# A change to a kernel

A Trainium2 kernel in raw Bass. Each change is traced through the code before it is run; then its result is given, and at the end why.

## The inputs

From the reference program:

~~~python
kernel_name = 'mk_hybrid_d1_jaxref_r8_8b4b0c'
~~~

The reference program's inputs, by name, type and shape:

~~~text
L0_attn_a_query: float32 [4, 512, 256]
L0_attn_a_key: float32 [2, 256, 256]
L0_attn_a_value: float32 [2, 256, 256]
L0_attn_a_Wqkv: float32 [768, 256]
L0_attn_a_Wproj: float32 [256, 256]
L0_attn_a_bproj: float32 [256]
L0_attn_b_Wq: float32 [256, 2048]
L0_attn_b_Wk: float32 [256, 2048]
L0_attn_b_Wv: float32 [256, 2048]
L0_attn_b_Wb: float32 [256, 16]
L0_attn_b_bb: float32 [16]
L0_attn_b_Wg: float32 [256, 2048]
L0_attn_b_Wo: float32 [2048, 256]
L0_attn_b_qconv_w: float32 [2048, 4]
L0_attn_b_qconv_b: float32 [2048]
L0_attn_b_kconv_w: float32 [2048, 4]
L0_attn_b_kconv_b: float32 [2048]
L0_attn_b_qn_w: float32 [128]
L0_attn_b_qn_b: float32 [128]
L0_attn_b_kn_w: float32 [128]
L0_attn_b_kn_b: float32 [128]
L0_ffn_w1: float32 [256, 256]
L0_ffn_w3: float32 [256, 256]
L0_ffn_w2: float32 [256, 256]
L0_ffn_wr: float32 [8, 256]
~~~

## The kernel

This version passes the check below. Parts that the changes do not touch are left out, as marked.

~~~python
# ... lines 1 to 5 stand in the diff
F32R = mybir.dt.float32r
ALU = mybir.AluOpType
ACT = mybir.ActivationFunctionType
AX = mybir.AxisListType
P = 128
EPS = 1e-5
NB, SEQ, D = 4, 512, 256
KD = D // P
NT = NB * SEQ // P
TPB = SEQ // P
NH, HN = 16, 16
SLOT = 32
HPG = P // HN
STACK = 3 * HN
# ... lines 20 to 29 stand in the diff
        return ctx.enter_context(nc.sbuf_tensor(f"ln_{name}_{tag}", shape, F32))
    stats = sb("stats", [P, tiles, 6])
    mean_var = sb("mean_var", [P, tiles, 2])
    var_eps = sb("var_eps", [P, tiles])
# ... lines 34 to 36 left out
    stats_done, aggregated, half_set, eps_added, rstd_ready, normed, transposed, hi_done, lo_done = (
        semaphore(f"ln_{s}_{tag}") for s in ("stats_done", "aggregated", "half_set", "eps_added", "rstd_ready",
                                             "normed", "transposed", "hi_done", "lo_done"))
    def statistics(dve, g):
        for n in range(g * group, (g + 1) * group):
            dve.bn_stats(stats[:, n, :], x_tok[:, n, :]).then_inc(stats_done, 1)
# ... lines 43 to 45 left out
    def constants(pool):
        pool.memset(minus_half[:], -0.5).then_inc(half_set, 1)
        pool.wait_ge(half_set, 1)
    def deviations(pool, g):
        c = slice(g * group, (g + 1) * group)
        pool.wait_ge(aggregated, (g + 1) * group)
        pool.tensor_scalar(var_eps[:, c], mean_var[:, c, 1], EPS, None, ALU.add).then_inc(eps_added, 1)
        pool.wait_ge(eps_added, g + 1)
        pool.tensor_tensor(rstd[:, c], var_eps[:, c], minus_half[:], ALU.pow).then_inc(rstd_ready, 1)
    def normalise(dve, g):
# ... lines 56 to 58 left out
        for t in range(group):
            n = g * group + t
            dve.tensor_scalar(xn[:, g % 2, t, :], x_tok[:, n, :], mean_var[:, n, 0:1], rstd[:, n:n + 1],
                              ALU.subtract, ALU.mult).then_inc(normed, 1)
    def transpose(pe, g):
        pe.wait_ge(normed, (g + 1) * group)
        if g >= turns:
            pe.wait_ge(lo_done, KD * (g - turns + 1))
# ... lines 67 to 71 left out
    def high_parts(act, g):
        act.wait_ge(transposed, g + 1)
        for k in range(KD):
            act.activation(xn_hi[:, k, g * cols:(g + 1) * cols], xt[g % turns][k][:], ACT.Copy).then_inc(hi_done, 1)
    def low_parts(dve, g):
        for k in range(KD):
            dve.wait_ge(hi_done, g * KD + k + 1)
# ... lines 79 to 86 stand in the diff
        xt = [[ctx.enter_context(nc.psum_tensor(f"ln_xt{i}{k}_a", [P, SEQ], F32)) for k in range(KD)]
              for i in range(2)]
        ln = layer_norm(nc, ctx, semaphore, "a", x_tok, ident, xn_hi, xn_lo, xt, NT, TPB)
        x_loaded = [semaphore(f"x_loaded{b}") for b in range(NB)]
        w_loaded, ident_zero, ident_ready, set_up, w_hi_ready, w_lo_ready = (semaphore(n) for n in (
            "w_loaded", "ident_zero", "ident_ready", "set_up", "w_hi_ready", "w_lo_ready"))
        block = ctx.enter_context(nc.Block())
        @block.sync
        def _(sp):
# ... lines 96 to 98 left out
            for dst, src in loads:
                sp.dma_start(dst, src).then_inc(w_loaded, 16)
            sp.wait_ge(w_loaded, 16 * len(loads))
        @block.gpsimd
        def _(pool):
            pool.memset(ident[:], 0.0).then_inc(ident_zero, 1)
# ... lines 105 to 117 left out
        def _(dve):
# ... lines 119 to 127 left out
            dve.wait_ge(w_hi_ready, 1)
            dve.tensor_tensor(w_lo[:], w_raw, f32(w_hi[:]), ALU.subtract).then_inc(w_lo_ready, 1)
# ... lines 130 to 136 left out
        def _(act):
            for g in range(NB):
                ln.high_parts(act, g)
                if g == 1:
                    act.wait_ge(w_loaded, 16 * len(loads))
                    act.activation(w_hi[:], w_raw, ACT.Copy).then_inc(w_hi_ready, 1)
def softmax_attention(nc, semaphore, w_hi, w_lo, k_stack, v_tok, bias_rows, x_tok, xn_hi, xn_lo, ident, ctx_tok):
# ... lines 144 to 149 left out
    with ExitStack() as ctx:
        def sb(name, shape, dt=F32):
            return ctx.enter_context(nc.sbuf_tensor(name, shape, dt))
        def psum(name, shape):
            return ctx.enter_context(nc.psum_tensor(name, shape, F32))
        def sem(name):
            return semaphore(name)
# ... lines 157 to 170 left out
        bias_added = sem("a_bias_added")
        proj_done = sem("a_proj_done")
        dense_hi_done = sem("a_dense_hi_done")
        dense_lo_done = sem("a_dense_lo_done")
        stacked = [[sem(f"a_stacked{i}{q}") for q in range(quads)] for i in range(2)]
        v_done = sem("a_v_done")
        v_copied = sem("a_v_copied")
        scores_done = sem("a_scores_done")
        max_done = sem("a_max_done")
        max_t_done = sem("a_max_t_done")
        max_hi_done = sem("a_max_hi_done")
        max_lo_done = sem("a_max_lo_done")
        max_rows = [sem(f"a_max_rows{q}") for q in range(quads)]
        scores_t_done = sem("a_scores_t_done")
        probs_done = sem("a_probs_done")
        pv_done = sem("a_pv_done")
        ctx_copied = sem("a_ctx_copied")
        ctx_t_done = sem("a_ctx_t_done")
        rden_done = sem("a_rden_done")
        ctx_done = sem("a_ctx_done")
        block = ctx.enter_context(nc.Block())
        @block.sync
        def _(sp):
            def stack(g, quad):
                i, hs = g % 2, slice(quad * 4, quad * 4 + 4)
                rows = slice(quad * 4 * HN, (quad + 1) * 4 * HN)
                sp.wait_ge(dense_hi_done, 2 * g + 2)
                sp.wait_ge(dense_lo_done, 2 * g + 2)
                if g >= 2:
                    sp.wait_ge(scores_t_done, 2 * ((g - 2) * chunks + (quad + 1) * TPB))
                for dst, w, parts in ((q_stack[i], 0, (dense_hi, dense_lo, dense_hi)),
                                      (k_stack[i], 1, (dense_hi, dense_hi, dense_lo))):
                    for r, src in enumerate(parts):
                        sp.dma_start(f32(dst[r * HN:(r + 1) * HN, hs, :]),
                                     f32(src[rows, i, w, :])).then_inc(stacked[i][quad], 16)
            def rows(g, quad):
                i, hs = g % 2, slice(quad * 4, quad * 4 + 4)
                for r, src, done in ((STACK, max_hi, max_hi_done), (STACK + 1, max_lo, max_lo_done)):
                    sp.wait_ge(done, quads * g + quad + 1)
                    sp.dma_start(f32(q_stack[i][r:r + 1, hs, :]), f32(src[:, quad, :])).then_inc(max_rows[quad], 16)
# ... lines 211 to 222 left out
        def _(pool):
            pool.tensor_tensor(x_tok[:], x_tok[:], bias_rows[:].unsqueeze(1).to_broadcast([P, NT, D]),
                               ALU.add).then_inc(bias_added, 1)
        @block.tensor
        def _(pe):
# ... lines 228 to 247 left out
            def transpose_max(g, quad):
                pe.wait_ge(max_done, g * tiles_per_group + (quad + 1) * tiles_per_quad)
                js = slice(quad * tiles_per_quad, (quad + 1) * tiles_per_quad)
                pe.transpose(misc[0:tiles_per_quad, 0:P], neg_max[:, g % 2, js], ident[:]).then_inc(max_t_done, 1)
# ... lines 252 to 404 left out
        def _(dve):
# ... lines 406 to 422 left out
            def normalise(q):
# ... lines 424 to 448 left out
def project_context(nc, semaphore, w, ctx_tok, ident, x_tok):
    with ExitStack() as ctx:
# ... lines 451 to 454 left out
        turned_done, copied_act, copied_dve, acc_done, added = (
            semaphore(s) for s in ("p_turned_done", "p_copied_act", "p_copied_dve", "p_acc_done", "p_added"))
# ... lines 457 to 485 left out
        def _(act):
            for b in range(NB):
                act.wait_ge(turned_done, b + 1)
                if b >= 2:
                    act.wait_ge(acc_done, 2 * (b - 1))
                act.activation(ctx_t[:, b % 2, 0, :], turned[b % 2][0][:], ACT.Copy).then_inc(copied_act, 1)
        @block.vector
        def _(dve):
            def copy(b):
                dve.wait_ge(turned_done, b + 1)
# ... lines 496 to 499 left out
            for b in range(NB):
                if b + 1 < NB:
                    copy(b + 1)
                for half in range(2):
# ... lines 504 to 506 left out
                    dve.tensor_tensor(x_tok[:, t:t + 2, :], acc[n % 4][:], x_tok[:, t:t + 2, :],
                                      ALU.add).then_inc(added, 1)
def norm_and_ffn(nc, semaphore, tag, weights, xn_hi, xn_lo, ident, x_tok, ahead=None):
    w_in_raw, w_in_hi, w_in_lo, w3, w2 = weights
    with ExitStack() as ctx:
        def sb(name, shape, dt=F32):
            return ctx.enter_context(nc.sbuf_tensor(f"f_{name}_{tag}", shape, dt))
        def psum(name, shape):
            return ctx.enter_context(nc.psum_tensor(f"f_{name}_{tag}", shape, F32))
        def sem(name):
            return semaphore(f"f_{name}_{tag}")
# ... lines 518 to 522 left out
        masked = sb("masked", [P, NT, NE])
# ... lines 524 to 542 left out
        ln = layer_norm(nc, ctx, semaphore, tag, x_tok, ident, xn_hi, xn_lo, xt, NT, TPB)
# ... lines 544 to 546 left out
        (rank_set, w_hi_ready, w_lo_ready, router_done, router_read, logits_done, route,
         gap_ready, ratio_ready, gates_ready, up_done, up_read, mid_done, mid_read, acc_done,
         summed_ready, tail_done, tail_read, rows_done, rows_added) = (sem(n) for n in names)
# ... lines 550 to 564 left out
        def _(pe):
            def router(g):
                tok, j = slice(g * SEQ, (g + 1) * SEQ), 0
                pe.wait_ge(ln.lo_done, KD * (g + 1))
# ... lines 569 to 603 left out
            pe.wait_ge(w_hi_ready, 1)
            pe.wait_ge(w_lo_ready, 1)
# ... lines 606 to 636 left out
        def _(act):
            act.activation(w_in_hi[:], w_in_raw[:], ACT.Copy).then_inc(w_hi_ready, 1)
            ln.high_parts(act, 0)
            def copy_logits(g):
# ... lines 641 to 643 left out
                act.activation(logit_rows[:, g % 2, :], rows[:], ACT.Copy).then_inc(router_read, 1)
# ... lines 645 to 663 left out
        def _(dve):
            dve.wait_ge(w_hi_ready, 1)
            dve.tensor_tensor(w_in_lo[:], w_in_raw[:], f32(w_in_hi[:]), ALU.subtract).then_inc(w_lo_ready, 1)
# ... lines 667 to 678 left out
            step = 1
            wide = [P, NT, NE]
            for pick in range(2):
                src = logits if pick == 0 else masked
                dve.wait_ge(route, step)
                dve.tensor_reduce(top[:, pick, :], src[:], AX.X, ALU.max).then_inc(route, 1)
                dve.wait_ge(route, step + 1)
                dve.tensor_tensor(same[:], src[:], top[:, pick, :].unsqueeze(2).to_broadcast(wide),
                                  ALU.is_equal).then_inc(route, 1)
                dve.wait_ge(route, step + 2)
                dve.tensor_tensor(ranked[:], same[:], rank[:].unsqueeze(1).to_broadcast(wide),
                                  ALU.mult).then_inc(route, 1)
                dve.wait_ge(route, step + 3)
                dve.tensor_reduce(first[:, pick, :], ranked[:], AX.X, ALU.max).then_inc(route, 1)
                dve.wait_ge(route, step + 4)
# ... lines 694 to 696 left out
                if pick == 0:
                    dve.wait_ge(route, step)
                    dve.scalar_tensor_tensor(masked[:], chosen[:, 0, :, :], -3.0e38, logits[:],
                                             ALU.mult, ALU.add).then_inc(route, 1)
                    step += 1
            dve.wait_ge(route, step)
            dve.tensor_tensor(gap[:], top[:, 1, :], top[:, 0, :], ALU.subtract).then_inc(gap_ready, 1)
            dve.wait_ge(ratio_ready, 1)
            dve.tensor_scalar(total[:], ratio[:], 1.0, None, ALU.add).then_inc(route, 1)
            dve.wait_ge(route, step + 1)
            dve.reciprocal(weight[:, 0, :], total[:]).then_inc(route, 1)
            dve.wait_ge(route, step + 2)
            dve.tensor_tensor(weight[:, 1, :], ratio[:], weight[:, 0, :], ALU.mult).then_inc(route, 1)
            dve.wait_ge(route, step + 3)
            for pick in range(2):
                dve.tensor_tensor(gates[:, pick, :, :], chosen[:, pick, :, :],
                                  weight[:, pick, :].unsqueeze(2).to_broadcast(wide), ALU.mult).then_inc(route, 1)
            dve.wait_ge(route, step + 5)
            dve.tensor_tensor(gates[:, 2, :, :], gates[:, 0, :, :], gates[:, 1, :, :], ALU.add).then_inc(gates_ready, 1)
# ... lines 716 to 720 left out
            dve.tensor_tensor(x_tok[0:NE, 0, :], rows[:, 0:D], x_tok[0:NE, 0, :], ALU.add).then_inc(rows_added, 1)
def norm_and_decay(nc, semaphore, w_beta, bias, xn_hi, xn_lo, ident, x_tok, beta_tok, keep_rows):
    with ExitStack() as ctx:
        def sb(name, shape, dt=F32):
            return ctx.enter_context(nc.sbuf_tensor(f"d_{name}", shape, dt))
        def sem(name):
            return semaphore(f"d_{name}")
# ... lines 728 to 740 stand in the diff
        @block.sync
        def _(sp):
            for i, b in enumerate(order):
                sp.wait_ge(keep_done, i + 1)
                sp.dma_start(keep_rows[:, b, :], keep[:, b, :]).then_inc(written, 16)
# ... lines 746 to 751 stand in the diff
        def _(pe):
            def turn(i):
                pe.wait_ge(beta_done, i + 1)
                b = order[i]
                for t in range(TPB):
                    last = pe.transpose(turned[:, b * TPB + t, :], beta_rows[:, b, t * P:(t + 1) * P],
                                        ident[0:LH, 0:LH])
                last.then_inc(turned_done, 1)
            pe.wait_ge(w_hi_ready, 1)
            pe.wait_ge(w_lo_ready, 1)
            for i, b in enumerate(order):
                if b == 0:
                    pe.wait_ge(ln.lo_done, KD)
# ... lines 765 to 769 left out
                last.then_inc(z_done, 1)
# ... lines 771 to 776 left out
        def _(act):
            act.activation(w_hi[:], w_beta[:], ACT.Copy).then_inc(w_hi_ready, 1)
            for i, b in enumerate(order):
                act.wait_ge(z_done, i + 1)
                act.activation(beta_rows[:, b, :], z[b][:], ACT.Sigmoid, bias=bias[:]).then_inc(beta_done, 1)
                if i == 0:
                    ln.high_parts(act, 0)
        @block.vector
        def _(dve):
            dve.wait_ge(w_hi_ready, 1)
            dve.tensor_tensor(w_lo[:], w_beta[:], f32(w_hi[:]), ALU.subtract).then_inc(w_lo_ready, 1)
            ln.statistics(dve, 0)
            ln.normalise(dve, 0)
# ... lines 790 to 796 stand in the diff
    pool.tensor_scalar(w_hi[:, :, part, :], w_raw[:, :, part, :], 1.0, 0.0, ALU.mult, ALU.add).then_inc(hi_done, 1)
    pool.wait_ge(hi_done, count)
    pool.tensor_tensor(w_lo[:, :, part, :], w_raw[:, :, part, :], f32(w_hi[:, :, part, :]),
                       ALU.subtract).then_inc(ready, 1)
def first_head_weights(semaphore, w_raw, w_hi, w_lo, w_heads, others):
    loaded, constants_loaded, hi_done, ready = (semaphore(n) for n in (
        "first_loaded", "first_constants_loaded", "first_hi_done", "first_ready"))
    def load(sp):
        sp.dma_start(w_raw[:], w_heads[0]).then_inc(loaded, 16)
        for dst, src in others:
            sp.dma_start(dst, src).then_inc(constants_loaded, 16)
        sp.wait_ge(constants_loaded, 16 * len(others))
    def split(pool):
        pool.wait_ge(loaded, 16)
# ... lines 811 to 824 stand in the diff
        def psum(name, shape=(P, SEQ)):
            return ctx.enter_context(nc.psum_tensor(f"l_{name}", list(shape), F32))
        def sem(name):
            return semaphore(f"l_{name}")
        Q, K, G, V = range(4)
        w_raw, w_hi, w_lo = head_weights
# ... lines 831 to 837 stand in the diff
        scale = sb("scale", [P, 2, 2 * TPB])
# ... lines 839 to 844 stand in the diff
        values = sb("values", [P, 4, TPB, PAIR])
        gated = sb("gated", [P, 4, SEQ])
        proj_q, proj_k, proj_gv, turn_q, turn_k, score_a, score_b, outp = (psum(n) for n in (
            "proj_q", "proj_k", "proj_gv", "turn_q", "turn_k", "score_a", "score_b", "outp"))
        proj = (proj_q, proj_k)
        turn = (turn_q, turn_k)
        w_loaded, consts_set, w_hi_done, w_ready = (sem(n) for n in (
            "w_loaded", "consts_set", "w_hi_done", "w_ready"))
        keep_loaded = [sem(f"keep_loaded{i}") for i in range(4)]
        q_proj, k_proj, g_proj, v_proj = (sem(n) for n in ("q_proj", "k_proj", "g_proj", "v_proj"))
        q_tap, k_tap, q_step, k_step, q_conv, k_conv = (sem(n) for n in (
            "q_tap", "k_tap", "q_step", "k_step", "q_conv", "k_conv"))
        q_act, k_act, gate_act = (sem(n) for n in ("q_act", "k_act", "gate_act"))
# ... lines 858 to 865 stand in the diff
            (q_proj, k_proj), (q_tap, k_tap), (q_step, k_step), (q_conv, k_conv), (q_act, k_act))
        block = ctx.enter_context(nc.Block())
        def wait(eng, semaphore, count):
            if not isinstance(count, int) or count > 0:
                eng.wait_ge(semaphore, count)
# ... lines 871 to 876 stand in the diff
            for k in range(BODY):
                step(0, k, k)
            with eng.Fori(1, PAIRS) as pair:
                for k in range(BODY):
                    step(pair, k, pair * BODY + k)
            for k in range(lags):
                step(PAIRS, k, UNITS + k)
        @block.sync
# ... lines 885 to 893 stand in the diff
                    if not (isinstance(nxt, int) and nxt >= PAIRS):
                        sp.dma_start(w_raw[:], w_heads[bass.ds(nxt, 1)]).then_inc(w_loaded, 16)
            for k in range(BODY):
                step(0, k, k)
            with sp.Fori(1, PAIRS - 1) as pair:
                for k in range(BODY):
                    step(pair, k, pair * BODY + k)
# ... lines 901 to 903 left out
        def _(pool):
# ... lines 905 to 907 left out
            pool.tensor_copy(diag[:, 0:P], ident[:]).then_inc(consts_set, 1)
            def split_weights(pair, part):
                if part == Q:
                    wait(pool, w_loaded, 16 * pair)
                wait_apart(pool, (q_proj, k_proj, g_proj, v_proj)[part], BODY * pair)
                split_head_weights(pool, w_raw, w_hi, w_lo, part, w_hi_done, 4 * (pair - 1) + part + 1, w_ready)
            def scales(v, k, w):
# ... lines 915 to 917 left out
                wait(pool, norm_done[w], v - 1)
                pool.tensor_tensor(small[:, 1, tiles], st[:, :, 1], st[:, :, 4], ALU.subtract)
                pool.tensor_tensor(small[:, 2, tiles], st[:, :, 2], st[:, :, 5], ALU.add).then_inc(stat_step[w], 1)
# ... lines 921 to 923 left out
                pool.tensor_scalar(small[:, 4, tiles], small[:, 2, tiles], 1.0 / DK, EPS, ALU.mult,
                                   ALU.add).then_inc(stat_step[w], 1)
                wait(pool, stat_step[w], 4 * v + 2)
                pool.tensor_tensor(small[:, 6, tiles], small[:, 3, tiles], quarter[:, tiles],
                                   ALU.mult).then_inc(stat_step[w], 1)
                pool.tensor_scalar(small[:, 5, tiles], small[:, 0, tiles], -0.5, 0.0, ALU.mult, ALU.add)
                wait(pool, stat_step[w], 4 * v + 3)
                pool.tensor_tensor(small[:, 7, tiles], small[:, 6, tiles], small[:, 4, tiles],
                                   ALU.add).then_inc(stat_step[w], 1)
                wait(pool, stat_step[w], 4 * v + 4)
                pool.tensor_tensor(scale[:, i, tiles], small[:, 7, tiles], minus_half[:, tiles],
                                   ALU.pow).then_inc(scales_ready[w], 1)
# ... lines 936 to 946 stand in the diff
                    nxt = pair + 1
                    for part in (Q, K, G):
                        split_weights(nxt, part)
            for k in range(BODY):
                step(0, k, k)
            with pool.Fori(1, PAIRS - 1) as pair:
                for k in range(BODY):
                    step(pair, k, pair * BODY + k)
            for k in range(BODY):
# ... lines 956 to 965 stand in the diff
                b, e = k // 2, k % 2
                tok, ch, j = slice(b * SEQ, (b + 1) * SEQ), slice(e * DK, (e + 1) * DK), 0
                for kd in range(KD):
                    for lhs, rhs in split_passes(w_hi[:, kd, part, ch], w_lo[:, kd, part, ch],
                                                 xn_hi[:, kd, tok], xn_lo[:, kd, tok]):
# ... lines 971 to 973 left out
            def project_values(k):
                b, half = k // 2, k % 2
                for t in range(2):
                    n = b * TPB + half * 2 + t
                    tok, j = slice(n * P, (n + 1) * P), 0
                    for kd in range(KD):
                        for lhs, rhs in split_passes(xn_hi[:, kd, tok], xn_lo[:, kd, tok],
                                                     w_hi[:, kd, V, :], w_lo[:, kd, V, :]):
                            last = pe.matmul(proj_gv[:, t * PAIR:(t + 1) * PAIR], lhs, rhs,
                                             start=(j == 0), stop=(j == 3 * KD - 1))
                            j += 1
# ... lines 985 to 991 stand in the diff
                for t in range(TPB):
                    last = pe.transpose(turn[w][:, t * P:(t + 1) * P], conv[:, w, k % 2, t * P:(t + 1) * P], ident[:])
                last.then_inc(turned[w], 1)
            def turn_back(v, w):
                wait(pe, norm_done[w], v + 1)
                for t in range(TPB):
                    last = pe.transpose(turn[w][:, t * P:(t + 1) * P], normed[:, w, t, :], ident[:])
                last.then_inc(returned[w], 1)
            def step(pair, k, u):
                if has(u, 1):
                    for w in range(2):
                        turn_tokens(u - 1, (k - 1) % BODY, w)
                if has(u, 2):
# ... lines 1005 to 1024 stand in the diff
                    wait(pe, values_done, u)
                    project(proj_gv, G, k).then_inc(g_proj, 1)
                if has(u, 1):
                    turn_back(u - 1, 0)
# ... lines 1029 to 1049 stand in the diff
                    wait(pe, gated_done, min(v + 2, UNITS) if isinstance(v, int) else v + 2)
                    wait(pe, added, v)
                    head = 2 * (pair if k >= 4 else pair - 1)
                    for t in range(2):
                        for e in range(2):
                            tok = slice((half * 2 + t) * P, (half * 2 + t + 1) * P)
                            last = pe.matmul(outp[:, t * D:(t + 1) * D], gated[:, (2 * w + e) % 4, tok],
# ... lines 1057 to 1062 left out
        def _(act):
            def tap(pair, k, u, w):
# ... lines 1065 to 1067 left out
                act.activation(conv[:, w, m, :], proj[w][:], ACT.Copy,
                               scale=par[:, h, (w + 1) * TAPS - 1:(w + 1) * TAPS]).then_inc(tap_sem[w], 1)
            def silu(pair, k, u, w):
                h, m = 2 * pair + k % 2, k % 2
                wait_apart(act, conv_sem[w], u + 1)
                act.activation(conv[:, w, m, :], conv[:, w, m, :], ACT.Silu,
                               bias=par[:, h, 2 * TAPS + w:2 * TAPS + w + 1]).then_inc(act_sem[w], 1)
            def normalise(v, k, w):
# ... lines 1076 to 1081 stand in the diff
                                          scale=scale[:, m, j:j + 1], bias=shift[:, m, j:j + 1])
                last.then_inc(norm_done[w], 1)
# ... lines 1084 to 1090 stand in the diff
                before = (u - 1, (k - 1) % BODY)
                if has(u, 0):
# ... lines 1093 to 1098 stand in the diff
                    normalise(*before, 1)
                if has(u, 0):
                    wait(act, g_proj, u + 1)
# ... lines 1102 to 1104 left out
                if has(u, 1):
                    norm_affine(*before, 0)
                if has(u, 0):
# ... lines 1108 to 1114 stand in the diff
                h, m = 2 * pair + k % 2, k % 2
                if s == 1:
                    wait(dve, tap_sem[w], u + 1)
# ... lines 1118 to 1120 left out
                ins = dve.scalar_tensor_tensor(conv[:, w, m, s:], proj[w][:, 0:SEQ - s], par[:, h, tap:tap + 1],
                                               conv[:, w, m, s:], ALU.mult, ALU.add)
                ins.then_inc(conv_sem[w] if s == TAPS - 1 else step_sem[w], 1)
            def mask(score, v, k, at, n):
# ... lines 1125 to 1131 stand in the diff
                if has(u, 1):
                    v, m = u - 1, (k - 1) % 2
                    for w in range(2):
# ... lines 1135 to 1139 left out
                if has(u, 2):
                    v = u - 2
                    wait(dve, decay_done, v + 1)
                    wait(dve, read_out, v - 1)
# ... lines 1144 to 1166 stand in the diff
                if has(u, 3):
                    v, r = u - 3, (k - 3) % 4
                    wait(dve, read_out, v + 1)
                    wait(dve, gate_act, v + 1)
                    wait(dve, out_done, v - 2 - (k - 3) % 2)
                    dve.tensor_tensor(gated[:, r, :], outp[:], gate[:, r, :], ALU.mult).then_inc(gated_done, 1)
                if has(u, 1):
                    scan((k - 1) % 4, [1, 2, 3]).then_inc(decay_done, 1)
                if has(u, 0):
# ... lines 1176 to 1178 left out
                    wait(dve, read_out, u - half - 6)
                    dve.tensor_tensor(
# ... lines 1181 to 1183 left out
                        ALU.mult).then_inc(values_done, 1)
                if has(u, 4):
                    v, kk = u - 4, (k - 4) % BODY
# ... lines 1187 to 1189 left out
                    dve.tensor_tensor(x_tok[:, n:n + 2, :], outp[:].rearrange("p (t d) -> p t d", t=2),
                                      x_tok[:, n:n + 2, :], ALU.add).then_inc(added, 1)
            dve.wait_ge(consts_set, 4)
            steps(dve, step, 5)
def store(nc, semaphore, x_tok, out):
    with ExitStack() as ctx:
        stored = semaphore("stored")
        block = ctx.enter_context(nc.Block())
        @block.sync
# ... lines 1199 to 1206 stand in the diff
        return held[-1]
    with ExitStack() as ctx:
        def sb(name, shape, dt=F32, scope=ctx):
            return scope.enter_context(nc.sbuf_tensor(name, shape, dt))
        x_tok = sb("x_tok", [P, NT, D])
        ident = sb("ident", [P, P])
        xn_hi = sb("xn_hi", [P, KD, NB * SEQ], F32R)
        xn_lo = sb("xn_lo", [P, KD, NB * SEQ], F32R)
# ... lines 1215 to 1219 left out
        with ExitStack() as first:
# ... lines 1221 to 1223 left out
            with ExitStack() as attn:
# ... lines 1225 to 1229 left out
                loads = ((raw, w_qkv), (proj_w[:], w_proj), (bias_rows[:], b_proj.to_broadcast([P, D])),
                         (ffn[0][:], w_in), (ffn[3][:], w_mid), (ffn[4][:], w_out), (beta_w[:], w_beta),
                         (beta_bias[:], b_beta))
                load_and_norm(nc, semaphore, loads, x, ident, x_tok, xn_hi, xn_lo, qkv, k_stack, v_tok)
                softmax_attention(nc, semaphore, qkv[1], qkv[2], k_stack, v_tok, bias_rows, x_tok, xn_hi, xn_lo,
                                  ident, ctx_tok)
            project_context(nc, semaphore, proj_w, ctx_tok, ident, x_tok)
        with ExitStack() as second:
            head_weights = (sb("head_raw", [P, KD, 4, 2 * DK], scope=second),
# ... lines 1239 to 1255 stand in the diff
def kernel(**inputs):
    import numpy as np
    import concourse.bacc as bacc
    from concourse.bass_utils import run_bass_kernel_spmd
    def by_channel(a):
        return np.ascontiguousarray(a.reshape(-1, P, a.shape[-1]).transpose(1, 0, 2))
# ... lines 1262 to 1268 left out
    arrays = {
# ... lines 1270 to 1274 left out
        "w_mid": by_channel(a["L0_ffn_w3"].T),
        "w_out": by_channel(a["L0_ffn_w2"].T),
        "w_beta": by_channel(a["L0_attn_b_Wb"]),
        "b_beta": a["L0_attn_b_bb"][:, None],
        "w_heads": heads.transpose(2, 1, 0, 3, 4),
        "w_o": by_channel(a["L0_attn_b_Wo"]),
# ... lines 1281 to 1286 stand in the diff
            for n, v in arrays.items()}
    out = nc.dram_tensor("out", (NB, SEQ, D), F32, kind="ExternalOutput").ap()
    build(nc, out=out, **args)
    return run_bass_kernel_spmd(nc, [arrays], core_ids=[0]).results[0]["out"]
~~~

## The check

Each version is built for the chip and then run in the instruction-level simulator with its race detector on. The run must end, and the outputs must be finite and agree with the reference within bounds. A version can fail by a data race, a semaphore race, a deadlock, NaN or inf, wrong values, a read of memory that it has not written, or a refusal by the build. The simulator fills memory that was never written with NaN and refuses most reads of bytes that still belong to an earlier tile. The race detector takes semaphore waits and drains, with what follows from them, as order. Queue order serves between TensorE's matmuls and transposes, except in the row-tile case below; on another engine it does not order a compute instruction's write after an earlier compute instruction's read, whatever the distance. It also counts as data races, when nothing orders them, two engines on one PSUM bank and 32-partition quadrant, reads included; two matmuls from different row tiles of one tiling mode into one bank and quadrant; and two Pool instructions in which different Q7 cores both read or both write the same 16 partitions, the cores being counted from each operand's start partition. A wait on an engine's compute instruction covers its earlier compute instructions. Most reads of SBUF or PSUM bytes last written under another tensor's name are refused, padding included.

## Change 1, to the kernel above

~~~diff
--- before.py
+++ after.py
@@ -1,5 +1,4 @@
 from contextlib import ExitStack
-from types import SimpleNamespace
 import concourse.bass as bass
 from concourse import mybir
 F32 = mybir.dt.float32
@@ -20,10 +19,13 @@
 SOFT_SCALE = float(HN) ** -0.5
 NE = 8
 LH, DK, TAPS = 16, 128, 4
+HALF = SEQ // 2
 def f32(ap):
     return ap.bitcast(F32)
 def split_passes(hi_a, lo_a, hi_b, lo_b):
     return ((hi_a, hi_b), (hi_a, lo_b), (lo_a, hi_b))
+class Steps:
+    pass
 def layer_norm(nc, ctx, semaphore, tag, x_tok, ident, xn_hi, xn_lo, xt, tiles, group):
     cols, turns = group * P, len(xt)
     def sb(name, shape):
@@ -79,8 +81,10 @@
             c = slice(g * cols, (g + 1) * cols)
             dve.tensor_tensor(xn_lo[:, k, c], xt[g % turns][k][:], f32(xn_hi[:, k, c]),
                               ALU.subtract).then_inc(lo_done, 1)
-    return SimpleNamespace(statistics=statistics, constants=constants, deviations=deviations, normalise=normalise,
-                           transpose=transpose, high_parts=high_parts, low_parts=low_parts, lo_done=lo_done)
+    steps = Steps()
+    steps.statistics, steps.normalise, steps.low_parts, steps.lo_done = statistics, normalise, low_parts, lo_done
+    steps.constants, steps.deviations, steps.transpose, steps.high_parts = constants, deviations, transpose, high_parts
+    return steps
 def load_and_norm(nc, semaphore, loads, x, ident, x_tok, xn_hi, xn_lo, qkv, k_stack, v_tok):
     w_raw, w_hi, w_lo = qkv
     with ExitStack() as ctx:
@@ -728,13 +732,14 @@
         w_hi = sb("w_hi", [P, KD, LH], F32R)
         w_lo = sb("w_lo", [P, KD, LH], F32R)
         beta_rows = sb("beta_rows", [LH, NB, SEQ])
-        keep = sb("keep", [LH, NB, SEQ])
+        keep = sb("keep", [LH, NB, SEQ + HALF])
+        zeros = sb("zeros", [LH, HALF])
         z = [ctx.enter_context(nc.psum_tensor(f"d_z{b}", [LH, SEQ], F32)) for b in range(NB)]
         turned = ctx.enter_context(nc.psum_tensor("d_turned", [P, NT, LH], F32))
         xt = [[ctx.enter_context(nc.psum_tensor(f"d_xt{k}", [P, P], F32)) for k in range(KD)]]
         ln = layer_norm(nc, ctx, semaphore, "c", x_tok, ident, xn_hi, xn_lo, xt, 1, 1)
-        w_hi_ready, w_lo_ready, z_done, beta_done, keep_done, turned_done, copied, written = (
-            sem(n) for n in ("w_hi_ready", "w_lo_ready", "z_done", "beta_done", "keep_done", "turned_done",
+        zeros_set, w_hi_ready, w_lo_ready, z_done, beta_done, kept, keep_done, turned_done, copied, written = (
+            sem(n) for n in ("zeros_set", "w_hi_ready", "w_lo_ready", "z_done", "beta_done", "kept", "keep_done", "turned_done",
                              "copied", "written"))
         block = ctx.enter_context(nc.Block())
         order = list(range(1, NB)) + [0]
@@ -746,6 +751,7 @@
             sp.wait_ge(written, 16 * NB)
         @block.gpsimd
         def _(pool):
+            pool.memset(zeros[:], 0.0).then_inc(zeros_set, 1)
             ln.constants(pool)
             ln.deviations(pool, 0)
         @block.tensor
@@ -790,7 +796,12 @@
             ln.low_parts(dve, 0)
             for i, b in enumerate(order):
                 dve.wait_ge(beta_done, i + 1)
-                dve.tensor_scalar(keep[:, b, :], beta_rows[:, b, :], -1.0, 1.0, ALU.mult, ALU.add).then_inc(keep_done, 1)
+                dve.tensor_scalar(keep[:, b, 0:SEQ], beta_rows[:, b, :], -1.0, 1.0, ALU.mult, ALU.add).then_inc(kept, 1)
+                dve.wait_ge(kept, i + 1)
+                if i == 0:
+                    dve.wait_ge(zeros_set, 1)
+                dve.tensor_tensor_scan(keep[:, b, SEQ:], keep[:, b, HALF:SEQ], zeros[:], 1.0, ALU.mult,
+                                       ALU.add).then_inc(keep_done, 1)
             dve.wait_ge(turned_done, NB)
             dve.tensor_copy(beta_tok[:], turned[:]).then_inc(copied, 1)
 def split_head_weights(pool, w_raw, w_hi, w_lo, part, hi_done, count, ready):
@@ -811,14 +822,17 @@
         for part in range(4):
             split_head_weights(pool, w_raw, w_hi, w_lo, part, hi_done, part + 1, ready)
         pool.wait_ge(ready, 4)
-    return SimpleNamespace(load=load, split=split)
-def linear_attention(nc, semaphore, head_weights, w_heads, wo, par, norm, xn_hi, xn_lo, ident, beta_tok, keep_rows, x_tok):
+    steps = Steps()
+    steps.load, steps.split = load, split
+    return steps
+def linear_attention(nc, semaphore, head_weights, w_heads, wo, par, norm, k_norm, xn_hi, xn_lo, ident, beta_tok, keep_rows, x_tok):
     PAIRS, BODY = LH // 2, 2 * NB
     UNITS = PAIRS * BODY
     PAIR = 2 * DK
-    WIDTH = [SEQ - i * P for i in range(TPB)]
-    START = [0, 512, 1024, 896]
+    WIDTH = [HALF - i * P % HALF for i in range(TPB)]
+    START = [0, 2 * HALF, HALF, 2 * HALF + P]
     CAUSAL = sum(WIDTH)
+    FIRST = HALF // P
     with ExitStack() as ctx:
         def sb(name, shape, dt=F32):
             return ctx.enter_context(nc.sbuf_tensor(f"l_{name}", shape, dt))
@@ -831,7 +845,7 @@
         minus_half = sb("minus_half", [P, 2 * TPB])
         quarter = sb("quarter", [P, 2 * TPB])
         diag = sb("diag", [P, SEQ])
-        keep = sb("keep", [P, 4, SEQ])
+        keep = sb("keep", [P, 4, SEQ + HALF])
         conv = sb("conv", [P, 2, 2, SEQ])
         stats = sb("stats", [P, 2, 2 * TPB, 6])
         small = sb("small", [P, 8, 2 * TPB])
@@ -839,6 +853,9 @@
         shift = sb("shift", [P, 2, 2 * TPB])
         normed = sb("normed", [P, 2, TPB, DK])
         qk = sb("qk", [P, 2, 2, SEQ])
+        k_tok = sb("k_tok", [P, 2, 3, FIRST, DK])
+        q_late = sb("q_late", [P, 4, HALF])
+        state = sb("state", [P, 2, DK])
         decay = sb("decay", [P, CAUSAL])
         masked = sb("masked", [P, 2, CAUSAL])
         gate = sb("gate", [P, 4, SEQ])
@@ -858,8 +875,10 @@
         turned, stats_done, stat_step, scales_ready, norm_done, returned, qk_ready = (
             (sem(f"{n}_q"), sem(f"{n}_k")) for n in (
                 "turned", "stats_done", "stat_step", "scales_ready", "norm_done", "returned", "qk_ready"))
-        score_a_done, score_b_done, score_c_done = (sem(n) for n in ("score_a_done", "score_b_done", "score_c_done"))
-        decay_done, masked_a, masked_b, masked_c = (sem(n) for n in ("decay_done", "masked_a", "masked_b", "masked_c"))
+        score_a_done, score_b_done = (sem(n) for n in ("score_a_done", "score_b_done"))
+        decay_done, masked_a, masked_b = (sem(n) for n in ("decay_done", "masked_a", "masked_b"))
+        k_scaled, k_shifted, k_decayed, q_decayed, state_done = (sem(n) for n in (
+            "k_scaled", "k_shifted", "k_decayed", "q_decayed", "state_done"))
         values_done, read_out, gated_done, out_done, added = (sem(n) for n in (
             "values_done", "read_out", "gated_done", "out_done", "added"))
         proj_sem, tap_sem, step_sem, conv_sem, act_sem = (
@@ -871,6 +890,8 @@
         def wait_apart(eng, semaphore, count):
             wait(eng, semaphore, count)
             eng.nop(nofuse=True)
+        def keep_count(pair, k):
+            return 16 * (2 * (pair if k >= 1 else pair - 1) + (k - 1) % BODY // 4 + 1)
         def has(u, lag):
             return not isinstance(u, int) or 0 <= u - lag < UNITS
         def steps(eng, step, lags):
@@ -885,9 +906,10 @@
         def _(sp):
             def step(pair, k, u):
                 wait(sp, decay_done, u - 3)
+                wait(sp, q_decayed, u - 3)
                 b, e = k // 2, k % 2
                 row = keep_rows[bass.ds(2 * pair + e, 1), b, :]
-                sp.dma_start(keep[:, k % 4, :], row.to_broadcast([P, SEQ])).then_inc(keep_loaded[k % 4], 16)
+                sp.dma_start(keep[:, k % 4, :], row.to_broadcast([P, SEQ + HALF])).then_inc(keep_loaded[k % 4], 16)
                 if k == BODY - 1:
                     wait(sp, w_ready, 4 * pair)
                     nxt = pair + 1
@@ -936,11 +958,34 @@
                 wait(pool, scales_ready[w], 2 * v + 1)
                 pool.tensor_tensor(shift[:, i, tiles], small[:, 5, tiles], scale[:, i, tiles],
                                    ALU.mult).then_inc(scales_ready[w], 1)
+            def decayed(v, k, rows_in):
+                m, r = k % 2, k % 4
+                wide = [P, FIRST, DK]
+                wait(pool, norm_done[1], v + 1)
+                wait(pool, score_b_done, v - 1)
+                pool.tensor_tensor(k_tok[:, m, 0], normed[:, 1, 0:FIRST, :],
+                                   k_norm[:, 0, :].unsqueeze(1).to_broadcast(wide), ALU.mult).then_inc(k_scaled, 1)
+                wait(pool, keep_loaded[r], rows_in)
+                wait(pool, qk_ready[0], v + 1)
+                wait(pool, read_out, v - 3)
+                pool.tensor_tensor(q_late[:, r, :], qk[:, 0, m, HALF:], keep[:, r, SEQ:],
+                                   ALU.mult).then_inc(q_decayed, 1)
+                wait(pool, k_scaled, v + 1)
+                pool.tensor_tensor(k_tok[:, m, 1], k_tok[:, m, 0],
+                                   k_norm[:, 1, :].unsqueeze(1).to_broadcast(wide), ALU.add).then_inc(k_shifted, 1)
+                wait(pool, k_shifted, v + 1)
+                wait_apart(pool, decay_done, v + 1)
+                for i in range(FIRST):
+                    at = START[i] + WIDTH[i] - 1
+                    last = pool.tensor_scalar(k_tok[:, m, 2, i, :], k_tok[:, m, 1, i, :], decay[:, at:at + 1], None,
+                                              ALU.mult)
+                last.then_inc(k_decayed, 1)
             pool.wait_ge(consts_set, 4)
             def step(pair, k, u):
                 if has(u, 1):
                     for w in range(2):
                         scales(u - 1, (k - 1) % BODY, w)
+                    decayed(u - 1, (k - 1) % BODY, keep_count(pair, k))
                 if k == 0 and not isinstance(pair, int):
                     split_weights(pair, V)
                 if k == BODY - 1 and has(u, 0):
@@ -956,10 +1001,12 @@
                 u = (PAIRS - 1) * BODY + k
                 for w in range(2):
                     scales(u - 1, (k - 1) % BODY, w)
+                decayed(u - 1, (k - 1) % BODY, keep_count(PAIRS - 1, k))
                 if k == 0:
                     split_weights(PAIRS - 1, V)
             for w in range(2):
                 scales(UNITS - 1, BODY - 1, w)
+            decayed(UNITS - 1, BODY - 1, keep_count(PAIRS, 0))
         @block.tensor
         def _(pe):
             def project(out, part, k):
@@ -985,7 +1032,7 @@
                 return last
             def score(out, at, i, par_):
                 return pe.matmul(out[:, at:at + WIDTH[i]], qk[:, 1, par_, i * P:(i + 1) * P],
-                                 qk[:, 0, par_, i * P:SEQ], start=True, stop=True)
+                                 qk[:, 0, par_, i * P:i * P + WIDTH[i]], start=True, stop=True)
             def turn_tokens(v, k, w):
                 wait(pe, act_sem[w], v + 1)
                 wait(pe, qk_ready[w], v)
@@ -1005,20 +1052,27 @@
                     v, m = u - 2, k % 2
                     for w in range(2):
                         wait(pe, qk_ready[w], v + 1)
-                    wait(pe, masked_c, v)
-                    score(score_a, 0, 0, m).then_inc(score_a_done, 1)
+                    wait(pe, masked_a, v)
+                    score(score_a, 0, 0, m)
+                    score(score_a, HALF, 2, m).then_inc(score_a_done, 1)
+                    wait(pe, masked_b, v)
+                    wait(pe, state_done, v)
                     score(score_b, 0, 1, m)
-                    score(score_b, WIDTH[1], 3, m).then_inc(score_b_done, 1)
+                    score(score_b, P, 3, m)
+                    wait(pe, k_decayed, v + 1)
+                    kk = (k - 2) % BODY
+                    wait(pe, values_done, v + 1 - kk % 2)
+                    for i in range(FIRST):
+                        last = pe.matmul(score_b[:, 2 * P:2 * P + DK], k_tok[:, m, 2, i, :],
+                                         values[:, kk // 2, i, kk % 2 * DK:(kk % 2 + 1) * DK],
+                                         start=(i == 0), stop=(i == FIRST - 1))
+                    last.then_inc(score_b_done, 1)
                 if has(u, 0):
                     for w in range(2):
                         if k == 0:
                             wait(pe, w_ready, 4 * (pair - 1) + w + 1)
                         wait(pe, conv_sem[w], u)
                         project(proj[w], w, k).then_inc(proj_sem[w], 1)
-                if has(u, 2):
-                    v, m = u - 2, k % 2
-                    wait(pe, masked_a, v + 1)
-                    score(score_a, 0, 2, m).then_inc(score_c_done, 1)
                 if has(u, 0):
                     if k == 0:
                         wait(pe, w_ready, 4 * (pair - 1) + G + 1)
@@ -1029,21 +1083,27 @@
                 if has(u, 3):
                     v, kk = u - 3, (k - 3) % BODY
                     m, e, c = kk % 2, kk % 2, kk // 2
-                    wait(pe, masked_c, v + 1)
+                    wait(pe, masked_b, v + 1)
+                    wait(pe, state_done, v + 1)
+                    wait(pe, q_decayed, v + 1)
                     wait(pe, values_done, v + 2 - kk % 2)
                     wait(pe, added, v - 1)
-                    for i in reversed(range(TPB)):
-                        last = pe.matmul(outp[:, i * P:SEQ], values[:, c, i, e * DK:(e + 1) * DK],
-                                         masked[:, m, START[i]:START[i] + WIDTH[i]],
-                                         start=(i == TPB - 1), stop=(i == 0), skip_group_check=True)
+                    for i in (3, 2, None, 1, 0):
+                        if i is None:
+                            pe.matmul(outp[:, HALF:SEQ], state[:, m, :], q_late[:, kk % 4, :], start=False, stop=False,
+                                      skip_group_check=True)
+                        else:
+                            last = pe.matmul(outp[:, i * P:i * P + WIDTH[i]], values[:, c, i, e * DK:(e + 1) * DK],
+                                             masked[:, m, START[i]:START[i] + WIDTH[i]],
+                                             start=(i == TPB - 1), stop=(i == 0), skip_group_check=True)
                     last.then_inc(read_out, 1)
-                if has(u, 1):
-                    turn_back(u - 1, 1)
                 if has(u, 0):
                     if k == 0:
                         wait(pe, w_ready, 4 * (pair - 1) + V + 1)
                     wait(pe, gate_act, u + 1)
                     project_values(k).then_inc(v_proj, 1)
+                if has(u, 1):
+                    turn_back(u - 1, 1)
                 if has(u, 4):
                     v, kk = u - 4, (k - 4) % BODY
                     w, half = kk // 2, kk % 2
@@ -1076,6 +1136,8 @@
                 m = k % 2
                 wait(act, scales_ready[w], 2 * v + 2)
                 wait(act, returned[w], v)
+                if w == 1:
+                    wait(act, k_scaled, v)
                 for t in range(TPB):
                     j = w * TPB + t
                     last = act.activation(normed[:, w, t, :], turn[w][:, t * P:(t + 1) * P], ACT.Identity,
@@ -1084,7 +1146,9 @@
             def norm_affine(v, k, w):
                 m = k % 2
                 wait(act, returned[w], v + 1)
-                wait(act, score_c_done, v - 1)
+                wait(act, score_b_done, v - 1)
+                if w == 0:
+                    wait(act, q_decayed, v - 1)
                 act.activation(qk[:, w, m, :], turn[w][:], ACT.Identity, scale=norm[:, 2 * w:2 * w + 1],
                                bias=norm[:, 2 * w + 1:2 * w + 2]).then_inc(qk_ready[w], 1)
             def step(pair, k, u):
@@ -1093,6 +1157,11 @@
                     tap(pair, k, u, 0)
                 if has(u, 1):
                     normalise(*before, 0)
+                if has(u, 2):
+                    v = u - 2
+                    wait(act, score_b_done, v + 1)
+                    wait(act, read_out, v - 1)
+                    act.activation(state[:, k % 2, :], score_b[:, 2 * P:2 * P + DK], ACT.Copy).then_inc(state_done, 1)
                 if has(u, 0):
                     tap(pair, k, u, 1)
                 if has(u, 1):
@@ -1108,7 +1177,7 @@
                     silu(pair, k, u, 1)
                 if has(u, 1):
                     norm_affine(*before, 1)
-            steps(act, step, 1)
+            steps(act, step, 2)
         @block.vector
         def _(dve):
             def convolve(pair, k, u, w, s):
@@ -1125,7 +1194,7 @@
                 return dve.tensor_tensor(masked[:, k % 2, at:at + n], score[:, 0:n], decay[:, at:at + n], ALU.mult)
             def scan(r, tiles):
                 for i in tiles:
-                    last = dve.tensor_tensor_scan(decay[:, START[i]:START[i] + WIDTH[i]], keep[:, r, i * P:SEQ],
+                    last = dve.tensor_tensor_scan(decay[:, START[i]:START[i] + WIDTH[i]], keep[:, r, i * P:i * P + WIDTH[i]],
                                                   diag[:, 0:WIDTH[i]], 0.0, ALU.mult, ALU.add)
                 return last
             def step(pair, k, u):
@@ -1144,23 +1213,18 @@
                     wait(dve, score_a_done, v + 1)
                     mask(score_a, v, k, 0, 512).then_inc(masked_a, 1)
                     wait(dve, score_b_done, v + 1)
-                    mask(score_b, v, k, 512, 512).then_inc(masked_b, 1)
+                    mask(score_b, v, k, SEQ, CAUSAL - SEQ).then_inc(masked_b, 1)
                 if has(u, 0):
                     convolve(pair, k, u, 0, 1)
-                if has(u, 2):
-                    v = u - 2
-                    wait(dve, score_c_done, v + 1)
-                    mask(score_a, v, k, 1024, CAUSAL - 1024).then_inc(masked_c, 1)
-                if has(u, 0):
                     convolve(pair, k, u, 0, 2)
                     convolve(pair, k, u, 1, 1)
                     convolve(pair, k, u, 0, 3)
                     convolve(pair, k, u, 1, 2)
                 if has(u, 1):
                     v, kk = u - 1, (k - 1) % BODY
-                    rounds = 2 * (pair if k >= 1 else pair - 1) + kk // 4 + 1
-                    wait(dve, keep_loaded[kk % 4], 16 * rounds)
-                    wait(dve, masked_c, v)
+                    wait(dve, keep_loaded[kk % 4], keep_count(pair, k))
+                    wait(dve, masked_b, v)
+                    wait(dve, k_decayed, v)
                     scan(kk % 4, [0])
                 if has(u, 0):
                     convolve(pair, k, u, 1, 3)
@@ -1199,8 +1263,8 @@
         def _(sp):
             sp.dma_start(out.rearrange("b (t p) d -> p (b t) d", p=P), x_tok[:]).then_inc(stored, 16)
             sp.wait_ge(stored, 16)
-def build(nc, x, w_qkv, w_proj, b_proj, w_in, w_mid, w_out, w_beta, b_beta, w_heads, w_o, params, norms, out, stage=9):
-    keep_rows = nc.dram_tensor("keep_rows", [LH, NB, SEQ], F32, kind="Internal").ap()
+def build(nc, x, w_qkv, w_proj, b_proj, w_in, w_mid, w_out, w_beta, b_beta, w_heads, w_o, params, norms, k_norms, out):
+    keep_rows = nc.dram_tensor("keep_rows", [LH, NB, SEQ + HALF], F32, kind="Internal").ap()
     held = []
     def semaphore(name):
         held.append(nc.alloc_semaphore(name))
@@ -1239,17 +1303,19 @@
                             sb("head_hi", [P, KD, 4, 2 * DK], F32R, second),
                             sb("head_lo", [P, KD, 4, 2 * DK], F32R, second))
             wo = sb("wo", [P, LH, D], scope=second)
+            k_norm = sb("k_norm", [P, 2, DK], scope=second)
             par = sb("par", [P, LH, 2 * (TAPS + 1)], scope=second)
             norm = sb("norm", [P, 4], scope=second)
             beta_tok = sb("beta_tok", [P, NT, LH], scope=second)
             ahead = first_head_weights(semaphore, *head_weights, w_heads,
-                                       ((par[:], params), (norm[:], norms), (wo[:], w_o)))
+                                       ((par[:], params), (norm[:], norms), (k_norm[:], k_norms.to_broadcast([P, 2, DK])),
+                                        (wo[:], w_o)))
             norm_and_ffn(nc, semaphore, "b", ffn, xn_hi, xn_lo, ident, x_tok, ahead)
             nc.clear_and_free_semaphores(held)
             nc.all_engine_barrier()
             held.clear()
             norm_and_decay(nc, semaphore, beta_w, beta_bias, xn_hi, xn_lo, ident, x_tok, beta_tok, keep_rows)
-            linear_attention(nc, semaphore, head_weights, w_heads, wo, par, norm, xn_hi, xn_lo, ident, beta_tok,
+            linear_attention(nc, semaphore, head_weights, w_heads, wo, par, norm, k_norm, xn_hi, xn_lo, ident, beta_tok,
                              keep_rows, x_tok)
         norm_and_ffn(nc, semaphore, "d", ffn, xn_hi, xn_lo, ident, x_tok)
         store(nc, semaphore, x_tok, out)
@@ -1281,6 +1347,7 @@
         "params": np.concatenate(taps + biases, axis=-1).transpose(1, 0, 2),
         "norms": np.stack([a[f"L0_attn_b_{n}"] for n in ("qn_w", "qn_b", "kn_w", "kn_b")], axis=1),
     }
+    arrays["k_norms"] = np.stack([a["L0_attn_b_kn_w"], a["L0_attn_b_kn_b"]])[None]
     arrays = {n: np.ascontiguousarray(v) for n, v in arrays.items()}
     nc = bacc.Bacc("TRN2", target_bir_lowering=False, num_devices=1)
     args = {n: nc.dram_tensor(n, v.shape, mybir.dt.from_np(v.dtype), kind="ExternalInput").ap()
~~~

### Trace

1. Hunks in order.
   - `SimpleNamespace` becomes the class `Steps`, and `HALF = 256` is added.
   - norm_and_decay: `keep` becomes [16,4,768]. `zeros` and the semaphores `zeros_set` and `kept` are new, and a scan fills columns 512:768.
   - linear_attention: `WIDTH`, `START`, `CAUSAL` and `FIRST` change. `keep` widens; `k_tok`, `q_late` and `state` are new.
   - `score_c_done` and `masked_c` go. `k_scaled`, `k_shifted`, `k_decayed`, `q_decayed` and `state_done` come, with `keep_count`.
   - SP waits for `q_decayed`. Pool gains `decayed`.
   - PE: scores are regrouped, a state product goes to `score_b[:, 256:384]`, a state term goes into `outp`, and `turn_back(u - 1, 1)` moves later.
   - ACT: new waits, and a copy from `score_b` to `state`; the step lag becomes 2.
   - DVE: two masks instead of three, new scan lengths, new waits.
   - build and host: `k_norm` is loaded and `keep_rows` widens.

2. `Steps` attributes. The layer-norm members set are statistics, normalise, low_parts, lo_done, constants, deviations, transpose and high_parts, the same eight as before. `load` and `split` are also set. This closes.

3. Extra keep columns. The scan has initial value 1.0, multiplies by keep[256..511] and adds `zeros`, so column 512+t holds the product from token 256 through 256+t. Does it read before its inputs land? `dve.wait_ge(kept, i + 1)` covers `keep[:, b, 0:SEQ]`, and `zeros_set` at i=0 covers the memset. SP waits for `keep_done`, now set by the scan. Closed.

4. Index arithmetic. `i * P % HALF` gives 0, 128, 0, 128, so WIDTH = [256,128,256,128], START = [0,512,256,640] and CAUSAL = 768. Score_a holds tile 0 at 0:256 and tile 2 at 256:512. Score_b holds tile 1 at 0:128 and tile 3 at 128:256. Masks write 0:512 and 512:768, which matches START. The end columns in `decayed` are 255 and 639, both token 255. Correct.

5. Values. `k_tok[:, m, 2]` is tokens by channels, so the product with `values` is a key-channel by value-channel state, decayed to token 255. `q_late` carries the decay from 255 onward, so state.T @ q_late is the missing half of the output. The affine terms come from `k_norms` shaped [1,2,128] and broadcast. In `outp`, i=3 starts the bank, i=2 overwrites 256:384 and adds on 384:512, the state term adds on 256:512, then tiles 1 and 0 fill 0:256. By the has_written rule on the Trainium skill's PSUM page these sums are right. The state product's `start` clears score_b bits only after its scores are complete; nothing accumulates onto them later.

6. Ring buffers.
   - `q_late` has four slots: unit v waits for `read_out` v-3, so unit v-4 has been read.
   - `k_tok` has two: `score_b_done` v-1 covers unit v-2.
   - `state`: `read_out` v-1 covers unit v-2.
   - `normed` for K: ACT waits for `k_scaled` v.
   - `decay`: DVE waits for `k_decayed` v and `masked_b` v before scan [0].
   - `keep`: SP waits for both `decay_done` and `q_decayed` at u-3, so unit u-4 is consumed.
   - `keep_count(pair, k)` at k=0 gives 16·2·pair, and at k=1 it gives 16·(2·pair+1), the old rounds.

   All close.

7. Deadlock? At step u=10, PE scores unit 8 and needs `k_decayed` 9. Pool produces it during its step 9, which needs `decay_done` 9 (end of DVE step 9) and `qk_ready[0]` 9 (ACT step 9). DVE step 9 needs `read_out` 7 from PE step 9, whose state term needs `state_done` 7, and ACT copies unit 7... `v + 1` with v = u-3 = 6 is count 7, so that is unit 6, copied in ACT step 8. At u=2, the first trip, `k_decayed` 1 comes from Pool step 1. In the epilogue `decayed(UNITS - 1, ...)` supplies the last count and ACT's lag of 2 supplies the last state copy. The moved `turn_back(·, 1)` is needed only by ACT's last `norm_affine`, after `gate_act`. No cycle appears in the printed lines.

8. Legality and space. Pool operands `normed`, `qk`, `keep`, `decay` and `k_tok` are all SBUF. The ACT copy reads PSUM and writes fp32 SBUF. PSUM tensor count is unchanged at eight. Growth is about 10 KiB per partition net; the ffn allocations are left out, so no total can be formed.

9. PSUM banks. `score_b` is one bank across all quadrants. Its accessors are now PE writes, the DVE mask and a new ACT read. PE's next writes wait for both `masked_b` v and `state_done` v, so they are ordered against both readers. Are the two readers ordered against each other? ACT: `wait(act, score_b_done, v + 1)`, `wait(act, read_out, v - 1)`, then the activation from `score_b[:, 2 * P:2 * P + DK]`. DVE: `wait(dve, score_b_done, v + 1)`, then `mask(score_b, v, k, SEQ, CAUSAL - SEQ)` over `score_b[:, 0:256]`. Both are released by the same increment.

10. An indirect order could close it, so u=2, v=0 is followed.
   - Mask before copy? ACT's earlier waits in the step are on `proj_sem[0]`, raised by PE after the scores without waiting for this mask (its `conv_sem[0]` count 2 belongs to DVE step 1), `scales_ready[0]`, which depends on the unit-1 statistics placed before the masks in DVE's step, and `turned[0]` and `returned[0]`, whose counts here are raised in PE's step 1. `read_out` v-1 is not positive and is skipped; at u=10 it is count 7, unit 6, whose mask is two units old.
   - Copy before mask? DVE's waits before the mask are `decay_done` 1, its own, `read_out` v-1, `score_a_done` 1 and `score_b_done` 1. None follows this state copy. `tap(pair, k, u, 1)` follows the copy on ACT, but DVE meets its semaphore only in `convolve(pair, k, u, 1, 1)`, after the mask. The statistics lines left out need unit u-1's turned tokens, which PE issues before the scores of unit u-2, so they cannot depend on the copy either.

   No chain remains.

11. Different columns do not help: the Trainium skill's PSUM page says ScalarE-read with VectorE-read on one bank and quadrant collides even at disjoint columns. The check counts such reads as a race.

12. Weighing: the arithmetic, counts and buffers hold up. The unordered ACT and DVE reads of `score_b` occur for every unit, first at u=2, without depending on a rare schedule. The forecast is a data race by PSUM bank conflict.

Verdict before the run: it fails with a data race (chance of passing: 5 in 100).

### Result

The version failed with a data race.

~~~text
PsumBankConflict: PSUM bank conflict (core 0): Activation READ(l_score_b) and the earlier DVE READ(l_score_b) both use PSUM bank 6, partitions 0-31, and nothing orders them: the earlier instruction is DVE instruction #519 and engine Activation is only synchronized with DVE instructions through #513.
Prior Instruction I-7921 : DVE TensorTensor wait:S[l_score_b_done]>=1 out=[dt.float32@l_masked_set+512:[[1536, 128], [1, 256]]] in=[dt.float32@l_score_b_set:[[512, 128], [1, 256]], dt.float32@l_decay_set+512:[[768, 128], [1, 256]]] op=AluOpType.mult  update:S[l_masked_b]++1
Current Instruction I-7174 : ACT Activation wait:S[l_score_b_done]>=1 out=[dt.float32@l_state_set:[[256, 128], [1, 128]]] in=[dt.float32@l_score_b_set+256:[[512, 128], [1, 128]], 0, 1, 0] func=ActivationFunctionType.Copy  update:S[l_state_done]++1
~~~

## Trying a fix

Step 9 found this: DVE #519, the `masked_b` mask, and ACT's `state` copy both read `l_score_b`, bank 6, after `score_b_done` 1; ACT is synchronized only through #513. The copy needs a wait on this unit's `masked_b`, which step 10 shows waits for no such copy.

~~~diff
--- before.py
+++ after.py
@@ -1161,4 +1161,5 @@
                     v = u - 2
                     wait(act, score_b_done, v + 1)
+                    wait(act, masked_b, v + 1)
                     wait(act, read_out, v - 1)
                     act.activation(state[:, k % 2, :], score_b[:, 2 * P:2 * P + DK], ACT.Copy).then_inc(state_done, 1)
~~~

`masked_b` v+1 is raised by the mask of the same unit, so the copy follows that read, and PE's existing `state_done` wait keeps the next writes and the next mask behind the copy. The new risk is a cycle, but the mask needs only `score_b_done` v+1 and earlier units' work; the left-out statistics waits likely add none. A fault hidden until now, in values or a race later in the loop, weighs more. Chance of passing: 84 in 100.

The patched version passed the check.

The pass confirms that `wait(act, masked_b, v + 1)` cures the race; the patched version was not run on a chip. The forecast's "needs only `score_b_done` v+1 and earlier units' work" is false: DVE also waits for `decay_done` and `score_a_done` at v + 1, and it guessed at the statistics waits. The kept `score_b_done` wait is redundant. A DVE wait for `state_done` v + 1 before the mask would order them too; that form was not run.

## Why change 1 failed

The check text and the Trainium skill's PSUM page decide it: two engines may not use one bank and quadrant together, reads and disjoint columns included. Before the change DVE was the only reader of `score_b`, and PE's `masked_c` wait kept its writes behind it. On a chip, overlapping ScalarE and VectorE reads are measured to raise `PSUM_COLLISION` and mostly return wrong data.

The trace in hindsight. Steps 9 to 11 decided it, and they hold. Step 7 is wrong that the moved `turn_back(·, 1)` is needed only by ACT's last `norm_affine`: the next unit's `normalise` for w = 1 also has `wait(act, returned[w], v)`. That wait comes in the following step, so it adds no cycle.

Recounted: CAUSAL is 256 + 128 + 256 + 128 = 768, the end columns are 255 and 639, and the net growth is 10240 bytes per partition.

Step 10 leaned partly on left-out statistics lines; the message's #513 against #519 settles that they gave no order from the mask to the copy. Step 8 could form no space total; the failing version reached the simulator, which settles that doubt. The patched version's pass agrees with the trace's findings on deadlock, values and buffers under this check.

To carry over. When a change adds a second engine's access, even a read, to a PSUM bank and quadrant that another engine already uses, check that waits order the two accesses, directly or through a chain. A shared wait on the producer does not order two readers, and disjoint columns do not help.
